# A change to a kernel

A Trainium2 kernel in raw Bass. Each change is traced through the code before it is run; then its result is given, and at the end why.

## The inputs

From the reference program:

~~~python
kernel_name = 'mk_seq_postln_d2_jaxref_r8_3b80ca'
~~~

The reference program's inputs, by name, type and shape:

~~~text
L0_attn_x: float32 [1, 1024, 256]
L0_attn_z: float32 [4, 256, 256]
L0_attn_W_bc: float32 [128, 256]
L0_attn_W_dt: float32 [256, 64]
L0_attn_b_dt: float32 [256]
L0_attn_A_log: float32 [256, 32]
L0_attn_D_param: float32 [256]
L0_ffn_wq_gate: int32 [704, 256]
L0_ffn_s_gate: float32 [704]
L0_ffn_wq_up: int32 [704, 256]
L0_ffn_s_up: float32 [704]
L0_ffn_wq_down: int32 [256, 704]
L0_ffn_s_down: float32 [256]
L1_attn_W_in_states: float32 [512, 256]
L1_attn_W_in_gates: float32 [512, 256]
L1_attn_conv_w: float32 [512, 4]
L1_attn_conv_b: float32 [512]
L1_attn_W_dt: float32 [128, 512]
L1_attn_W_b: float32 [16, 512]
L1_attn_W_c: float32 [16, 512]
L1_attn_W_dtproj: float32 [512, 128]
L1_attn_b_dtproj: float32 [512]
L1_attn_A_log: float32 [512, 16]
L1_attn_D: float32 [512]
L1_attn_W_out: float32 [256, 512]
L1_ffn_ln1_w: float32 [256]
L1_ffn_ln2_w: float32 [256]
L1_ffn_wq: float32 [256, 2048]
L1_ffn_wk: float32 [256, 2048]
L1_ffn_wv: float32 [256, 2048]
L1_ffn_wo: float32 [2048, 256]
L1_ffn_gate_w: float32 [16, 256]
L1_ffn_eg_w: float32 [16, 176, 256]
L1_ffn_eu_w: float32 [16, 176, 256]
L1_ffn_ed_w: float32 [16, 256, 176]
L1_ffn_sg_w: float32 [352, 256]
L1_ffn_su_w: float32 [352, 256]
L1_ffn_sd_w: float32 [256, 352]
~~~

## The kernel

This version passes the check below. Parts that the changes do not touch are left out, as marked.

~~~python
from collections import deque
from contextlib import ExitStack
from dataclasses import dataclass
from functools import partial
import numpy as np
import concourse.bass as bass
from concourse import mybir
ALU = mybir.AluOpType
ACT = mybir.ActivationFunctionType
AX = mybir.AxisListType
F32 = mybir.dt.float32
BF16 = mybir.dt.bfloat16
I32 = mybir.dt.int32
P = 128
TOKENS, DIM = 1024, 256
SIZES = (256, 256, 256, 256)
CHUNKS, LAST = len(SIZES), len(SIZES) - 1
START = [sum(SIZES[:c]) for c in range(CHUNKS)]
T, TB = max(SIZES), max(SIZES) // P
KD = DIM // P
BANK = 512
# ... lines 22 to 29 left out
HEADS, HEAD = 16, 128
EXPERTS, TOPK, EXPERT_I, SHARED_I = 16, 6, 176, 352
MT = EXPERTS * EXPERT_I // P
ST = -(-SHARED_I // P)
# ... lines 34 to 40 stand in the diff
WO_GROUP = 4
GROUPS = [list(range(i, min(i + 2, MT + ST))) for i in range(MT, MT + ST, 2)]
GROUPS += [list(range(i, min(i + 2, MT))) for i in range(0, MT, 2)]
N_GROUPS = len(GROUPS)
SHARED_GROUPS = -(-ST // 2)
ROUTED_GROUPS = N_GROUPS - SHARED_GROUPS
FETCHES = [tile for g in GROUPS for tile in g]
OWN, KV_HALVES, HEAD_SLOT = (0, 4, 5), (1, 2), 3
LENT = 2
# ... lines 50 to 55 stand in the diff
_at = 0
for _name, _n in (("b_dt0", KD), ("A_log0", KD * STATE0), ("D0", KD), ("s_gate", FT), ("s_up", FT),
                  ("s_down", KD), ("conv_w", K1 * TAPS), ("conv_b", K1), ("b_dt1", K1),
                  ("A_log1", K1 * STATE1), ("D1", K1), ("ln1", KD), ("ln2", KD)):
# ... lines 60 to 62 left out
def blocks(c):
    return SIZES[c] // P
# ... lines 65 to 72 left out
SCORED = [(c, h, qb) for c in range(CHUNKS) for h in range(HEADS) for qb in range(blocks(c))]
PRODUCTS = [(c, h, j) for c in range(CHUNKS) for h in range(HEADS) for j in range(key_groups(c))]
class Signal:
    def __init__(self, sem, per, step=1):
        self.sem, self.per, self.step = sem, per, step
    def at(self, c, i=-1):
        return (c * self.per + (i if i >= 0 else self.per + i) + 1) * self.step
class Order:
    def __init__(self, sem):
        self.sem, self.count = sem, 0
    def tick(self):
        self.count += 1
        return self.sem, 1
class Stream:
    def __init__(self, engine):
        self.engine, self.passed = engine, {}
    def wait_ge(self, signal, c, i=-1):
        self.wait_value(signal.sem, signal.at(c, i))
    def wait_value(self, sem, value):
        if value > 0 and self.passed.get(id(sem), 0) < value:
            self.passed[id(sem)] = value
            self.engine.wait_ge(sem, value)
class Idle:
    engine = None
    def nothing(self, *_):
        pass
    load = load_x = dbc = project_dt = softplus_abs = softplus_x = softplus_log = softplus_sum = chore = nothing
    fetch = decay = drive = scan = weigh = carry = add_up = skip0 = skip1 = nothing
    to_tokens = norm_stats = norm_scale = to_channels = ffn_up = ffn_down = hs = nothing
# ... lines 102 to 108 stand in the diff
@dataclass
class Stage:
    run: partial
    parts: tuple
    after: tuple = ()
    gives: tuple = ()
    bank: tuple = ()
    among: tuple = WORK
    until: tuple = ()
    lag: float = 0.2
# ... lines 119 to 125 stand in the diff
    return "dve", sum(0.155 + 0.00104 * n for n in widths)
def act(*widths):
    return "act", sum(0.16 + 0.00086 * n for n in widths)
def pool(*widths):
    return "pool", sum(0.02 + 0.00245 * n for n in widths)
# ... lines 131 to 133 left out
class Lane:
    def __init__(self, stages, bonus=0.0, window=12):
        self.stages, self.bonus, self.window = stages, bonus, window
        self.queue, self.over = deque(), False
    def candidates(self):
        while len(self.queue) < self.window and not self.over:
            stage = next(self.stages, "over")
            if stage == "over":
                self.over = True
            elif stage is None:
                break
            else:
                self.queue.append([stage, 0, 0.0])
        blocked = set()
        for entry in self.queue:
            stage, i, _ = entry
            if stage.parts[i][0] not in blocked:
                yield entry
            blocked.update(engine for engine, _ in stage.parts[i:])
    def emitted(self, entry, over):
        entry[1] += 1
        entry[2] = over
        if entry[1] == len(entry[0].parts):
            self.queue.remove(entry)
class Units:
    def __init__(self, p, reached):
        self.p, self.reached, self.order, self.next = p, reached, [], [(0, 0), (0, 0)]
# ... lines 161 to 279 left out
class Chain:
# ... lines 281 to 285 left out
        p, size, layer = self.p, SIZES[c], min(g, 1)
# ... lines 287 to 293 left out
        before = (("decays", b, layer), ("drives", b, layer)) if b >= 0 else ()
# ... lines 295 to 311 left out
        after = (("out", c - 2),) if j == 2 and c > 1 else ()
# ... lines 313 to 322 left out
        size, n = SIZES[c], blocks(c)
# ... lines 324 to 358 left out
        size, n = SIZES[c], blocks(c)
# ... lines 360 to 365 left out
        yield from self.normalize(c, 2)
    def second(self):
        for c in range(CHUNKS):
# ... lines 369 to 375 stand in the diff
        yield Stage(partial(p.load, i), (DMA,), (("scan", i + 1),), (("in", i),), lag=6.0)
def chore_lane(p):
    for i, us in enumerate((1.8, 1.0, 1.2, 0.5)):
        yield Stage(partial(p.chore, i), (("dve", us),), (("in", (FFN_LOADS if i < 3 else MAMBA_LOADS) - 1),),
                    (("adjusted", i),))
class Attention:
    def __init__(self, p):
        self.p = p
# ... lines 384 to 391 stand in the diff
        if c:
            free = (("raised", c - 1, N_GROUPS - 1),) if r else (("qk_mm", c - 1, HEADS - 1), ("v_mm", c - 1, HEADS - 1))
        yield Stage(partial(p.rms_square, c, r), (act(*[DIM + 200] * n),), (given, *free), (("squared", c, r),),
# ... lines 395 to 399 left out
    def into_heads(self):
        p = self.p
        for c in range(CHUNKS):
            for h in range(HEADS):
                if h == 0:
                    yield from self.rms(c, 0, ("x3", c))
                bc, bh = divmod(c * HEADS + h - 4, HEADS)
# ... lines 407 to 412 left out
    def kv_free(self, c, h):
        bc, bh = divmod(c * HEADS + h - 3, HEADS)
        free = (("av", bc, bh),) if bc >= 0 else ()
# ... lines 416 to 420 left out
    def projections(self):
        p = self.p
        for c in range(CHUNKS):
            size, n = SIZES[c], blocks(c)
            for h in range(HEADS):
# ... lines 426 to 428 left out
                bc, bh = divmod(c * HEADS + h - 2, HEADS)
# ... lines 430 to 433 left out
    def scores(self):
        p = self.p
        for u, (c, h, qb) in enumerate(SCORED):
# ... lines 437 to 440 left out
            bc, bh = divmod(c * HEADS + h - 4, HEADS)
# ... lines 442 to 476 left out
    def results(self):
        p = self.p
        for c in range(CHUNKS):
            n, size = blocks(c), SIZES[c]
            for h in range(HEADS):
                yield Stage(partial(p.invert, c, h), (dve(2),), (("probs", c, h, n - 1),), (("inverse", c, h),))
                bc, bh = divmod(c * HEADS + h - 2, HEADS)
                free = (("aoT", bc, bh),) if bc >= 0 else ()
                yield Stage(partial(p.even_out, c, h), (act(*[HEAD + 100] * n),),
                            (("av", c, h), ("inverse", c, h), *free), (("evened", c, h),))
                bc, bh = divmod(c * HEADS + h - 4, HEADS)
                free = (("x4", bc, bh // WO_GROUP),) if bc >= 0 else ()
                yield Stage(partial(p.turn_out, c, h), (pe_turn(n), act(size)), (("evened", c, h), *free),
                            (("aoT", c, h),), ("out", c, h))
                if h % WO_GROUP == WO_GROUP - 1:
                    g = h // WO_GROUP
                    free = (("out", c - 1),) if c and g == 0 else ()
# ... lines 494 to 509 left out
    def routing(self):
        p = self.p
        for c in range(CHUNKS):
            n, size, last = blocks(c), SIZES[c], ("x4", c, HEADS // WO_GROUP - 1)
            yield from self.rms(c, 1, last)
            yield Stage(partial(p.residual, c), (pool(n * DIM),), (last, ("scaled", c, 1)), (("residual", c),))
            yield Stage(partial(p.route, c), (pe(*[2 * EXPERTS] * 2 * n), dve(32, 32), act(32)), (("hT", c, 1),),
# ... lines 517 to 525 stand in the diff
            for g, tiles in enumerate(GROUPS):
                width = len(tiles) * SIZES[c]
                free = (("down", c, g - 3),) if g >= 3 else ()
                yield Stage(partial(p.up_gate, c, g), (pe(width, width), act(width), dve(width)),
                            (("hT", c, 1), *[("expert", c, FETCH_OF[tile]) for tile in tiles], *free),
                            (("hidden", c, g),), ("moe_gate", c, g), ANY)
                yield Stage(partial(p.up, c, g), (pe(width, width), dve(width)),
                            (("hidden", c, g),), (("raised", c, g),), ("moe_up", c, g), ANY)
    def weighed(self):
        p = self.p
# ... lines 536 to 543 stand in the diff
            n = blocks(c)
            for g, tiles in enumerate(GROUPS):
                done = "raised" if g < SHARED_GROUPS else "weighted"
                yield Stage(partial(p.down, c, g), (pe(*[DIM] * len(tiles) * n),), ((done, c, g),),
                            (("down", c, g),), ("acc", c) if g == 0 else (), until=("moe", c) if g == 0 else ())
            yield Stage(partial(p.finish_sum, c), (("dve", 1.0 + 0.85 * n), POOL_POWER),
                        (("down", c, N_GROUPS - 1), ("residual", c)), (("moe", c), ("out_rstd", c)))
            yield Stage(partial(p.finish, c), (dve(*[DIM] * n),), (("out_rstd", c),), (("out", c),), holder=(c, 2))
            yield Stage(partial(p.store, c), (DMA,), (("out", c),), (("hn", c, 2),), lag=4.0)
EARLIER = {"pe": 0.0, "dve": 0.4, "act": 0.0, "pool": 1.0, "sp": 1.0}
LOADED = {("first",): 5.5}
def weave(p):
# ... lines 556 to 562 left out
    while True:
# ... lines 564 to 592 left out
        _, start, lane, entry, place = best
        stage, i, _ = entry
# ... lines 595 to 608 left out
        over = start + us
# ... lines 610 to 630 left out
        self.bank, self.order, self.users, self.holders = weave(Idle())
# ... lines 632 to 639 left out
def spans(c, j):
    found = []
    for i, kb in enumerate(group_keys(c, j)):
        for qb in queries_of(c, kb):
            lo = i * SIZES[c] + qb * P
# ... lines 645 to 649 left out
def build_program(nc, d, out):
    ctx = ExitStack()
    with ctx:
        def sb(name, shape, dt=F32):
            return ctx.enter_context(nc.sbuf_tensor(name, shape, dt))
        def many(name, n, shape, dt=F32):
            return [sb(f"{name}{i}", shape, dt) for i in range(n)]
        def semaphore(name):
            return ctx.enter_context(nc.semaphore(name))
        def signal(name, per, step=1):
            return Signal(semaphore(name), per, step)
# ... lines 661 to 668 left out
        def bank_of(*use):
            return shared[plan.bank[use]]
        cols = sb("cols", [P, NCOLS])
        ident = sb("ident", [P, P])
# ... lines 673 to 679 stand in the diff
        d0_plus1 = sb("d0_plus1", [P, KD])
        half_d1 = sb("half_d1", [P, K1])
        half_b1 = sb("half_sg", [P, FT])
# ... lines 683 to 696 left out
        def col(name, i=0, rows=P):
            at, _ = COLS[name]
# ... lines 699 to 715 left out
        rows = many("bc_rows", ROWS, [P, 2, T])
# ... lines 717 to 723 left out
        w_o = sb("w_o", [P, HEADS, DIM])
        head_w = many("streamed_w", 4, [P, 3 * DIM])
        kv = many("kv", 3, [P, 2, TOKENS])
        q = many("qT", 2, [P, T])
        probs = many("probs", PROBS, [P, TOKENS])
        pt = many("probsT", 2, [P, 2 * T])
        ao = many("ao", 2, [P, TB, HEAD])
        aot = many("aoT", WO_GROUP, [P, T])
# ... lines 732 to 739 stand in the diff
            if i in OWN:
                return own_w[OWN.index(i)][:, :]
            if i == HEAD_SLOT:
                return head_w[LENT][:, :]
            at = KV_HALVES.index(i) * 3 * DIM
# ... lines 745 to 750 stand in the diff
            at = 2 * n * START[c]
            return bc_dram[layer][at:at + 2 * n * SIZES[c]].rearrange("(n k t) -> n k t", n=n, k=2)
        first_in = semaphore("first_in")
# ... lines 754 to 760 stand in the diff
        halved = Signal(semaphore("halved"), 3)
        adjusted = Signal(semaphore("weights_adjusted"), 4)
        rows_in = [semaphore(f"rows_in{i}") for i in range(len(rows))]
        decayed = semaphore("decayed")
        driven = semaphore("driven")
        scanned = semaphore("scanned")
        weighed = semaphore("weighed")
        carried = semaphore("carried")
        added = semaphore("added")
        summed = semaphore("summed")
        skipped0 = signal("skipped0", KD)
        skipped1 = signal("skipped1", K1)
        x0_in = [Signal(semaphore(f"x0_in{i}"), 1, 16) for i in range(2)]
# ... lines 774 to 819 left out
        kv_in = [semaphore(f"kv_in{i}") for i in range(len(kv))]
# ... lines 821 to 826 left out
        score_mm = semaphore("score_mm")
        neg_max = semaphore("neg_max")
        exped = semaphore("exped")
        inverted = signal("inverted", HEADS)
        turn_mm = semaphore("turn_mm")
        pt_scalar = semaphore("pt_moved_scalar")
        pt_vector = semaphore("pt_moved_vector")
        av_mm = semaphore("av_mm")
# ... lines 835 to 840 left out
        router_mm = signal("router_mm", 1)
        logits_ready = signal("logits_ready", 1)
        logits_exped = signal("logits_exped", 1)
# ... lines 844 to 855 stand in the diff
        final_var = signal("final_var", 1)
        final_rstd = signal("final_rstd", 1)
        final_normed = signal("final_normed", 1)
        written = signal("written", 1, 16)
        def wait_unit(e, sem, c, layer, k=-1):
# ... lines 861 to 868 left out
        def wait_slot_free(e, c, layer, k):
            before = plan.unit[c, layer, k] - len(state)
            if before >= 0:
                bc, bl, bk = plan.order[before]
                if bc == 0:
                    e.wait_value(summed, plan.sum_of[bc, bl, bk] + 1)
                else:
                    e.wait_value(added, plan.add_of[bc, bl, bk + (bk % STATES[bl] == 0)] + 1)
# ... lines 877 to 886 left out
        def wait_rows(e, g):
            e.wait_value(rows_in[g % len(rows)], (g // len(rows) + 1) * 16)
# ... lines 889 to 894 left out
        def wait_scratch(e, *user):
            at = plan.users.index(user)
# ... lines 897 to 928 left out
        def wait_pt_free(e, c, h, j):
            n = turns(c, h, j) - 2
            e.wait_value(av_mm, n)
            e.wait_ge(split_ready, c - 1)
# ... lines 933 to 939 left out
        def wait_kv_free(e, c, h):
            bc, bh = divmod(head(c, h) - len(kv), HEADS)
            if bc < 0:
                return
            e.wait_value(av_mm, turns(bc, bh, key_groups(bc) - 1))
            if bc < LAST:
                e.wait_ge(kv_stored[bh % 2], bc, bh // 2)
            if bh == HEADS - 1:
                for i in KV_HALVES:
                    e.wait_ge(moe_down, bc, last_in(i))
        def wait_probs_free(e, c, h, qb):
            u = scores(c, h, qb) - 1 - len(probs)
            if u >= 0:
                bc, bh, _ = SCORED[u]
                e.wait_value(turn_mm, turns(bc, bh, key_groups(bc) - 1))
        def wait_hn_free(e, *holder):
            at = plan.holders.index(holder)
            if at:
                c, kind = plan.holders[at - 1]
                e.wait_ge((*rms_mm, written)[kind], c)
        def wait_head_w(e, c, h):
# ... lines 961 to 966 stand in the diff
            return t.rearrange("p (a b) -> p a b", b=size)
        class Sync(Idle):
            engine = "sp"
            def __init__(self, e):
                self.e, self.dma = e, e.engine.dma_start
            def begin(self):
                for tile, name in ((cols[:, :], "cols"), (w_bc0[:, :, :], "w_bc0"), (w_dt0[:, :], "w_dt0"),
                                   (ident[:, :], "ident")):
                    self.dma(tile, d[name]).then_inc(first_in, 16)
            def load_x(self, c):
                e, x0 = self.e, x0s[c % 2]
                e.wait_ge(skipped0, c - 2)
                self.dma(x0[:, :, 0:SIZES[c]], d["x0T"][:, :, START[c]:START[c] + SIZES[c]]).then_inc(x0_in[c % 2].sem, 16)
            def load(self, i):
# ... lines 981 to 987 stand in the diff
                    to = words[name][:, :].bitcast(I32)
                else:
                    to = w_dtproj[:, :]
                loaded = ffn_in if i < FFN_LOADS else mamba_in if i < MAMBA_LOADS else moe_in
                self.dma(to, d[name]).then_inc(loaded, 16)
            def fetch(self, g, c, layer, k):
                e = self.e
                e.wait_value(weighed, g - len(rows) + 1)
                e.wait_ge(rows_stored[layer], c)
                src = bc_of(layer, c)[part_of(layer, k)[1]].partition_broadcast(P)
                self.dma(rows[g % len(rows)][:, :, 0:SIZES[c]], src).then_inc(rows_in[g % len(rows)], 16)
            def fetch_head(self, c, h):
                e = self.e
                bc, bh = divmod(head(c, h) - 4, HEADS)
                if bc >= 0:
                    e.wait_ge(qk_mm, bc, bh)
                    e.wait_ge(v_mm, bc, bh)
                if h == LENT:
                    e.wait_ge(moe_down, c - 1, last_in(HEAD_SLOT))
                self.dma(head_w[h % 4][:, :], d["w_head"][h]).then_inc(head_in[h % 4].sem, 16)
            def place(self, c, h):
# ... lines 1009 to 1013 left out
                self.dma(kv[kv_slot(c, h)][:, :, 0:START[c]],
                         kv_dram[h, :, :, 0:START[c]]).then_inc(kv_in[kv_slot(c, h)], 16)
            def fetch_expert(self, c, n):
# ... lines 1017 to 1023 left out
                    if c < LAST:
                        e.wait_ge(kv_stored[(HEADS - 1) % 2], c)
                else:
                    e.wait_ge(qk_mm, c, HEADS - 4 + LENT)
# ... lines 1028 to 1033 stand in the diff
                         hn[:, 0:blocks(c), :]).then_inc(written.sem, 16)
            def end(self):
                for signal_ in (rows_stored[0], rows_stored[1], written):
                    self.e.wait_ge(signal_, LAST)
                for signal_ in kv_stored:
                    self.e.wait_ge(signal_, LAST - 1)
        class Tensor(Idle):
# ... lines 1041 to 1044 left out
            def take_bank(self, i, sem, value):
                if i in self.free:
                    self.e.wait_value(*self.free[i])
                self.free[i] = (sem, value)
                return shared[i]
            def take(self, use, signal_, c, n=-1):
                return self.take_bank(plan.bank[use], signal_.sem, signal_.at(c, n))
            def project(self, to, weights, moving):
                instruction = None
                for k, (weight, m) in enumerate(zip(weights, moving)):
                    instruction = self.matmul(to, weight, m, start=k == 0, stop=k == len(weights) - 1)
                return instruction
# ... lines 1057 to 1061 left out
            def add_up(self, g, c, layer, k):
# ... lines 1063 to 1068 left out
                e.wait_value(weighed, g + 1)
                tiles = slot_of(c, layer, k)
                to = sum_of(c, layer, half)
# ... lines 1072 to 1082 left out
            def project_dt(self, c):
# ... lines 1084 to 1086 left out
                for k in range(KD):
                    mm = self.project(b[:, k * size:(k + 1) * size], [w_dt0[:, k * P:(k + 1) * P]],
                                      [dbc[0:RANK0, 0:size]])
                mm.then_inc(dt_mm.sem, 1)
            def to_tokens(self, c, j):
                self.e.wait_ge((skipped0, ffn_added, mamba_added)[j], c)
                b = self.take(("tok", c, j), normed, c, j)
                src = by_tile(s[:, 0:KD * SIZES[c]], SIZES[c]) if j else sum0[:, :, 0:SIZES[c]]
# ... lines 1095 to 1102 left out
            def ffn_up(self, c, i):
# ... lines 1104 to 1107 left out
                for j, weight in enumerate((w_gate0, w_up0)):
                    mm = self.project(b[0:n, j * size:(j + 1) * size],
# ... lines 1110 to 1179 left out
            def make_qk(self, c, h):
# ... lines 1181 to 1184 left out
                for j in range(2):
                    mm = self.project(b[:, j * size:(j + 1) * size],
# ... lines 1187 to 1189 left out
            def score(self, c, h, qb):
# ... lines 1191 to 1196 left out
                sides, to = score_bank(c, h, qb)
# ... lines 1198 to 1200 left out
                for at in range(0, n_keys, BANK):
                    upto = min(at + BANK, n_keys)
# ... lines 1203 to 1214 left out
            def apply(self, c, h, j):
# ... lines 1216 to 1222 left out
                for i, kb in enumerate(group_keys(c, j)):
                    for qb in queries_of(c, kb):
                        at = i * SIZES[c] + qb * P
                        mm = self.matmul(b[:, qb * HEAD:(qb + 1) * HEAD], moving[:, at:at + P],
                                         tile[:, 1, kb * HEAD:(kb + 1) * HEAD], start=kb == 0 and qb == 0,
                                         stop=kb == START[c] // P + qb, skip_group_check=True)
                mm.then_inc(av_mm, 1)
            def turn_out(self, c, h):
                self.e.wait_ge(ao_ready, c, h)
                b = self.take(("out", c, h), aot_ready, c, h)
                self.turned(b, [(tb * P, ao[h % 2][:, tb, :]) for tb in range(blocks(c))]).then_inc(out_mm.sem, 1)
            def project_out(self, c, g):
                e = self.e
                e.wait_ge(aot_ready, c, (g + 1) * WO_GROUP - 1)
                e.wait_value(moe_in, MOE_IN)
                b = self.take(("wo", c, g), x4_ready, c, g)
                heads = range(g * WO_GROUP, (g + 1) * WO_GROUP)
                for tb in range(blocks(c)):
                    mm = self.project(b[:, tb * DIM:(tb + 1) * DIM],
                                      [aot[head(c, h) % len(aot)][:, tb * P:(tb + 1) * P] for h in heads],
                                      [w_o[:, h, :] for h in heads])
                mm.then_inc(wo_mm.sem, 1)
            def route(self, c):
                e, hT = self.e, hTs[1]
                e.wait_ge(hT_ready[1], c)
                e.wait_value(moe_in, MOE_IN)
                b = self.take(("route", c), logits_ready, c)
                for tb in range(blocks(c)):
                    mm = self.project(b[:, tb * EXPERTS:(tb + 1) * EXPERTS],
                                      [hT[:, k, tb * P:(tb + 1) * P] for k in range(KD)],
                                      [w_router[:, k, :] for k in range(KD)])
                mm.then_inc(router_mm.sem, 1)
# ... lines 1255 to 1263 stand in the diff
                e.wait_ge(hT_ready[1], c)
                for i, tile in enumerate(GROUPS[g]):
                    n = FETCH_OF[tile]
                    wait_expert_w(e, c, n)
                    weight = slot(c, n)
                    mm = self.project(b[:, i * size:(i + 1) * size],
                                      [weight[:, (j * KD + k) * P:(j * KD + k + 1) * P] for k in range(KD)],
                                      [hT[:, k, 0:size] for k in range(KD)])
                return mm
            def up_gate(self, c, g):
                b = self.take(("moe_gate", c, g), moe_gated, c, g)
                self.hidden(b, c, g, 0).then_inc(moe_gate_mm.sem, 1)
# ... lines 1276 to 1291 stand in the diff
                    e.wait_ge(moe_up, c, g)
                else:
                    e.wait_ge(moe_weighed, c, g - SHARED_GROUPS)
                if g == 0:
                    self.take(("acc", c), moe_added, c)
                b = bank_of("acc", c)
                for i, tile in enumerate(GROUPS[g]):
                    n = FETCH_OF[tile]
                    for tb in range(blocks(c)):
                        at = i * size + tb * P
                        mm = self.matmul(b[:, tb * DIM:(tb + 1) * DIM], hh[g % len(hh)][:, at:at + P],
# ... lines 1303 to 1305 left out
                mm.then_inc(moe_down.sem, 1)
        class Scalar(Idle):
# ... lines 1308 to 1310 left out
            def begin(self):
                self.e.wait_value(first_in, FIRST_IN)
                for tile, name, n in ((a0, "A_log0", STATE0), (a1, "A_log1", STATE1)):
                    at, size = COLS[name]
                    self.activation(tile[:, :, :], cols[:, at:at + size].rearrange("p (k n) -> p k n", n=n),
                                    ACT.Exp).then_inc(a_raised.sem, 1)
            def decay(self, g, c, layer, k):
# ... lines 1318 to 1321 left out
                if before >= 0:
# ... lines 1323 to 1325 left out
                    else:
                        e.wait_value(weighed, before + 1)
                to = unit_bank(g, size)
# ... lines 1329 to 1446 left out
            def make_qk(self, c, h):
# ... lines 1448 to 1450 left out
                bc, bh = divmod(head(c, h) - len(q), HEADS)
# ... lines 1452 to 1457 left out
                if c < LAST:
# ... lines 1459 to 1464 left out
                    self.dma(kv_dram[h, :, :, START[c]:START[c] + size],
                             tile[:, :, START[c]:START[c] + size]).then_inc(kv_stored[h % 2].sem, 16)
# ... lines 1467 to 1475 left out
            def turn(self, c, h, j):
# ... lines 1477 to 1481 left out
                src, dst = bank_of("turn", c, h, j), pt_of(c, h, j)
# ... lines 1483 to 1485 left out
            def even_out(self, c, h):
# ... lines 1487 to 1489 left out
                e.wait_ge(out_mm, *divmod(head(c, h) - len(ao), HEADS))
# ... lines 1491 to 1494 left out
            def turn_out(self, c, h):
                e, g = self.e, head(c, h)
                e.wait_ge(out_mm, c, h)
                bc, bh = divmod(g - len(aot), HEADS)
                e.wait_ge(wo_mm, bc, bh // WO_GROUP)
                self.activation(aot[g % len(aot)][:, 0:SIZES[c]], bank_of("out", c, h)[:, 0:SIZES[c]],
                                ACT.Copy).then_inc(aot_ready.sem, 1)
            def route(self, c):
                e, ex = self.e, route[:, 0, 0:blocks(c), :]
                e.wait_ge(logits_ready, c)
                self.activation(ex, ex, ACT.Exp).then_inc(logits_exped.sem, 1)
# ... lines 1506 to 1514 stand in the diff
                if g >= len(hh):
                    e.wait_ge(moe_down, c, g - len(hh))
                else:
                    e.wait_ge(moe_down, c - 1)
                self.activation(hh[g % len(hh)][:, 0:upto], bank_of("moe_gate", c, g)[:, 0:upto], ACT.Tanh,
                                scale=0.5).then_inc(moe_tanh.sem, 1)
        class Vector(Idle):
# ... lines 1522 to 1526 left out
            def settle(self):
                self.e.wait_value(self.order.sem, self.order.count)
            def begin(self):
# ... lines 1530 to 1534 left out
                memset(route[:, :, :, :], 0.0).then_inc(zeroed.sem, 1)
                for i, tile in enumerate((a0, a1)):
                    e.wait_ge(a_raised, 0, i)
                    self.ts(tile[:, :, :], tile[:, :, :], -1.0, None, ALU.mult).then_inc(a_ready.sem, 1)
                e.wait_value(first_in, FIRST_IN)
                at = {name: slice(lo, lo + n) for name, (lo, n) in COLS.items()}
                self.ts(d0_plus1[:, :], cols[:, at["D0"]], 1.0, None, ALU.add).then_inc(a_ready.sem, 1)
                self.ts(half_d1[:, :], cols[:, at["D1"]], 0.5, None, ALU.mult).then_inc(halved.sem, 1)
                self.ts(half_b1[:, :], cols[:, at["s_gate"]], 0.5, None, ALU.mult).then_inc(halved.sem, 1)
                self.stt(gate_up[:, :], cols[:, at["s_gate"]], 0.5, cols[:, at["s_up"]], ALU.mult,
                         ALU.mult).then_inc(halved.sem, 1)
                e.wait_ge(zeroed, 0)
            def chore(self, i):
                e = self.e
                if i < 3:
                    e.wait_value(ffn_in, FFN_IN)
# ... lines 1551 to 1553 left out
                elif i == 3:
                    e.wait_value(mamba_in, MAMBA_IN)
# ... lines 1556 to 1691 left out
            def gate(self, c, g):
                e, size = self.e, SIZES[c]
                to = gate[:, 2 * g:2 * g + 2, 0:size]
# ... lines 1695 to 1703 left out
            def project_y(self, c):
                e, upto, size = self.e, KD * SIZES[c], SIZES[c]
# ... lines 1706 to 1709 left out
            def rms_mean(self, c, r):
                e, st, n = self.e, stats_b[r], blocks(c)
                e.wait_ge(squared[r], c)
                self.ts(st[:, 0:n, 1], st[:, 0:n, 0], 1.0 / DIM, RMS_EPS, ALU.mult, ALU.add).then_inc(mean_sq[r].sem, 1)
# ... lines 1714 to 1719 left out
            def score(self, c, h, qb):
# ... lines 1721 to 1724 left out
                e.wait_ge(ao_ready, *divmod(head(c, h) - len(soft), HEADS))
# ... lines 1726 to 1731 left out
            def turn(self, c, h, j):
# ... lines 1733 to 1737 left out
                src, dst = bank_of("turn", c, h, j), pt_of(c, h, j)
# ... lines 1739 to 1741 left out
            def project_out(self, c, g):
                e, n = self.e, blocks(c)
                e.wait_ge(wo_mm, c, g)
                if g == 0:
                    e.wait_ge(final_normed, c - 1)
                else:
# ... lines 1748 to 1763 stand in the diff
                self.settle()
                self.tt(ex, logits, self.over(c, small[0]), ALU.subtract).then_inc(logits_ready.sem, 1)
# ... lines 1766 to 1772 stand in the diff
                self.settle()
                e.engine.reciprocal(small[1], small[1]).then_inc(*self.order.tick())
                self.settle()
                tt(prob, ex, self.over(c, small[1]), ALU.mult).then_inc(*self.order.tick())
                mine = prob.unsqueeze(3).to_broadcast(pairs_shape)
                other = prob.unsqueeze(2).to_broadcast(pairs_shape)
# ... lines 1779 to 1783 left out
                e.wait_value(moe_in, MOE_IN)
                self.settle()
                tt(above, other, mine, ALU.is_gt).then_inc(*self.order.tick())
                tt(equal, other, mine, ALU.is_equal).then_inc(*self.order.tick())
                self.settle()
                tt(equal, equal, before, ALU.mult).then_inc(*self.order.tick())
                self.settle()
                tt(above, above, equal, ALU.add).then_inc(*self.order.tick())
                self.settle()
# ... lines 1793 to 1799 stand in the diff
                self.settle()
                tt(chosen, prob, keep, ALU.mult).then_inc(*self.order.tick())
                self.settle()
                total(small[2], chosen, AX.X).then_inc(*self.order.tick())
# ... lines 1804 to 1819 stand in the diff
                e.wait_ge(moe_tanh, c, g)
                self.stt(to, to, 1.0, bank_of("moe_gate", c, g)[:, 0:upto], ALU.add,
                         ALU.mult).then_inc(moe_gated.sem, 1)
            def up(self, c, g):
                e, upto = self.e, len(GROUPS[g]) * SIZES[c]
                to = hh[g % len(hh)][:, 0:upto]
                e.wait_ge(moe_gated, c, g)
                e.wait_ge(moe_up_mm, c, g)
                self.stt(to, bank_of("moe_up", c, g)[:, 0:upto], 0.5, to, ALU.mult, ALU.mult).then_inc(moe_up.sem, 1)
            def weigh_up(self, c, g):
                if g < SHARED_GROUPS:
                    return
# ... lines 1832 to 1839 stand in the diff
                e.wait_ge(residual, c)
                self.tt(flat(x4[:, 0:n, :]), bank_of("acc", c)[:, 0:n * DIM], flat(x3[c % 2][:, 0:n, :]),
                        ALU.add).then_inc(moe_added.sem, 1)
                e.wait_ge(moe_added, c)
                self.statistics([x4[:, tb, :] for tb in range(n)], st).then_inc(final_var.sem, 1)
            def finish(self, c):
# ... lines 1846 to 1849 left out
                self.scaled([hn[:, tb, :] for tb in range(n)], x, st).then_inc(final_normed.sem, 1)
        class Pool(Idle):
# ... lines 1852 to 1854 left out
            def drive(self, g, c, layer, k):
# ... lines 1856 to 1859 left out
                self.tt(drive[g % len(drive)][:, :, 0:size], w_of(layer, c)[:, PAIR * half:PAIR * (half + 1), 0:size],
                        rows_of(g, c, 0), ALU.mult).then_inc(driven, 1)
            def add_up(self, g, c, layer, k):
# ... lines 1863 to 1865 left out
                e.wait_value(weighed, g + 1)
                to = sum_of(c, layer, half)
# ... lines 1868 to 1878 left out
                self.tt(to, so_far, slot_of(c, layer, k), ALU.add).then_inc(added, 1)
# ... lines 1880 to 1908 left out
def tiles_of(a, rows=P):
# ... lines 1910 to 1913 left out
def columns(a):
    t = tiles_of(a)
    return t.reshape(P, -1)
def halves(a):
    bits = np.ascontiguousarray(a, np.float32).view(np.uint32)
    bits = ((bits + 0x7FFF + ((bits >> 16) & 1)) >> 16).astype(np.uint16)
    return np.ascontiguousarray(bits).view(np.int32)
def kernel(**inputs):
# ... lines 1922 to 1933 left out
    def moe_tiles(gate, up, down):
        def in_tiles(w):
            w = tiles_of(w)
            return w.reshape(P, -1, KD, P).transpose(1, 3, 2, 0).reshape(-1, P, KD * P)
        return np.concatenate([in_tiles(gate), in_tiles(up), tiles_of(down).swapaxes(0, 1)], axis=2)
    w_moe = np.concatenate([
# ... lines 1940 to 1947 stand in the diff
    earlier = np.tile((e[None, :] < e[:, None]).astype(np.float32).reshape(1, -1), (P, 1))
    arrays = {
        "x0T": tiles_of(a["L0_attn_x"][0].T),
        "cols": np.concatenate([columns(per_partition[n]) for n in COLS], axis=1),
        "w_bc0": tiles_of(a["L0_attn_W_bc"].T),
        "w_dt0": a["L0_attn_W_dt"].T,
# ... lines 1954 to 1959 left out
        "w_out1": tiles_of(a["L1_attn_W_out"].T),
        "w_router": tiles_of(a["L1_ffn_gate_w"].T),
        "w_head": qkv,
        "w_o": tiles_of(a["L1_ffn_wo"]),
        "w_moe": w_moe,
        "ident": np.eye(P, dtype=np.float32),
# ... lines 1966 to 1972 stand in the diff
    dram = {k: nc.dram_tensor(f"in_{k}", list(v.shape), mybir.dt.from_np(v.dtype), kind="ExternalInput").ap()
            for k, v in arrays.items()}
    out = nc.dram_tensor("out", [TOKENS, DIM], F32, kind="ExternalOutput").ap()
    build_program(nc, dram, out)
    r = run(nc, [{f"in_{k}": v for k, v in arrays.items()}], core_ids=[0])
    return r.results[0]["out"].reshape(1, TOKENS, DIM)
~~~

## The check

Each version is built for the chip and then run in the instruction-level simulator with its race detector on. The run must end, and the outputs must be finite and agree with the reference within bounds. A version can fail by a data race, a semaphore race, a deadlock, NaN or inf, wrong values, a read of memory that it has not written, or a refusal by the build. The simulator fills memory that was never written with NaN and refuses most reads of bytes that still belong to an earlier tile.

## Change 1, to the kernel above

~~~diff
--- before.py
+++ after.py
@@ -34,7 +34,6 @@
 LN_EPS, RMS_EPS = 1e-5, 1e-6
 SCALE = 1.0 / float(np.sqrt(np.float32(HEAD)))
 MASKED = -1e9
-PARTS = 3
 UNITS = (STATE0, STATE1 * HALVES1)
 STATES = (STATE0, STATE1)
 SCAN_BANKS, DRIVES, SLOTS, ROWS, PROBS = 3, 3, 3, 5, 4
@@ -50,6 +49,11 @@
 DEPTH = len(OWN) + len(KV_HALVES) + 1
 GROUP_OF = [g for g, tiles in enumerate(GROUPS) for _ in tiles]
 FETCH_OF = {tile: n for n, tile in enumerate(FETCHES)}
+CW = 2
+CW_ROWS = [[(i, e, max(e * EXPERT_I - tile * P, 0), min((e + 1) * EXPERT_I - tile * P, P))
+            for i, tile in enumerate(tiles) for e in range(EXPERTS)
+            if e * EXPERT_I < (tile + 1) * P and (e + 1) * EXPERT_I > tile * P]
+           for tiles in GROUPS[SHARED_GROUPS:]]
 def last_in(slot):
     return GROUP_OF[max(range(slot, len(FETCHES), DEPTH))]
 COLS = {}
@@ -102,7 +106,7 @@
     conv_taps = conv_silu = x_proj = project_delta = gate = gate_y = project_y = nothing
     fetch_head = rms_square = rms_mean = rms_scale = rms_turn = residual = place = make_v = make_qk = nothing
     score = invert = turn = apply = even_out = turn_out = project_out = nothing
-    fetch_expert = store = route = route_rank = route_pick = turn_weights = up_gate = up = weigh_up = down = nothing
+    fetch_expert = fetch_weights = store = route = route_rank = route_pick = turn_weights = up_gate = up = weigh_up = down = nothing
     finish_sum = finish = nothing
 SCORES, WORK, WIDE, ANY = ((0,), (1,)), ((2,), (3,), (4,)), ((0, 1),), ((0,), (1,), (2,), (3,), (4,))
 SCANS, WIDE_SCANS = ((5,), (6,), (7,)), ((5, 6),)
@@ -119,7 +123,7 @@
     user: tuple = ()
     holder: tuple = ()
 def pe(*columns):
-    return "pe", sum(0.018 + 0.00175 * n for n in columns)
+    return "pe", sum(0.025 + 0.0019 * n for n in columns)
 def pe_turn(n):
     return "pe", 0.13 * n
 def dve(*widths):
@@ -369,7 +373,7 @@
             yield from self.between(c)
             yield from self.behind(c)
 LOADS = ("wq_gate", "wq_up", "wq_down", "w_in1", "w_x1", "w_dtproj", "w_out1", "w_router", "earlier", "mask_b",
-         "ident_b", "spread_b", "w_o")
+         "ident_b", "w_o")
 FFN_LOADS, MAMBA_LOADS = 3, 7
 def load_lane(p):
     for i in range(len(LOADS)):
@@ -384,8 +388,9 @@
     def lanes(self):
         return [Lane(self.into_heads(), 0.4, 8), Lane(self.projections(), 0.4, 8), Lane(self.scores(), 0.5, 6),
                 Lane(self.products(), 0.6, 8), Lane(self.results(), 0.7, 8), Lane(self.experts(), 0.3, 2),
-                Lane(self.routing(), 0.8, 8), Lane(self.hidden(), 0.5, 6), Lane(self.weighed(), 0.6, 4),
-                Lane(self.sums(), 0.7, 6)]
+                Lane(self.routing(), 0.8, 8), Lane(self.weights(), 0.8, 2),
+                Lane(self.hidden(), 0.5, 6),
+                Lane(self.weighed(), 0.6, 4), Lane(self.sums(), 0.7, 6)]
     def rms(self, c, r, given):
         p, size, n = self.p, SIZES[c], blocks(c)
         free = ()
@@ -517,9 +522,17 @@
                         (("logits", c),), ("route", c))
             yield Stage(partial(p.route_rank, c), (dve(32, 2, 32, *[512] * n * 2),),
                         (("logits", c), ("av", c, HEADS - 1)), (("ranked", c),))
-            yield Stage(partial(p.route_pick, c), (dve(512, *[40] * 10),), (("ranked", c),), (("split", c),))
+            yield Stage(partial(p.route_pick, c), (dve(512, *[40] * 5),), (("ranked", c),), (("split", c),))
             yield Stage(partial(p.turn_weights, c), (pe(40 * n), act(size)), (("split", c),), (("cwT", c),),
-                        ("weights", c), ANY)
+                        ("weights", c), ANY, lag=2.5)
+    def weights(self):
+        p = self.p
+        for c in range(CHUNKS):
+            for r, rows in enumerate(CW_ROWS):
+                bc, br = divmod(c * ROUTED_GROUPS + r - CW, ROUTED_GROUPS)
+                free = (("weighted", bc, SHARED_GROUPS + br),) if bc >= 0 else ()
+                yield Stage(partial(p.fetch_weights, c, r), (("sp", 0.1 * len(rows)),), (("cwT", c), *free),
+                            (("cw", c, r),), lag=4.0)
     def hidden(self):
         p = self.p
         for c in range(CHUNKS):
@@ -536,8 +549,8 @@
         for c in range(CHUNKS):
             for g in range(SHARED_GROUPS, N_GROUPS):
                 width = len(GROUPS[g]) * SIZES[c]
-                yield Stage(partial(p.weigh_up, c, g), (pe(width // 2), dve(width)), (("cwT", c), ("raised", c, g)),
-                            (("weighted", c, g),), ("moe_weigh", c, g), ANY)
+                yield Stage(partial(p.weigh_up, c, g), (dve(width),),
+                            (("cw", c, g - SHARED_GROUPS), ("raised", c, g)), (("weighted", c, g),))
     def sums(self):
         p = self.p
         for c in range(CHUNKS):
@@ -673,7 +686,6 @@
         ident_b = sb("ident_b", [P, P], BF16)
         mask_b = sb("mask_b", [P, P], BF16)
         earlier = sb("earlier", [P, EXPERTS * EXPERTS], BF16)
-        spread_b = sb("spread_b", [PARTS * EXPERTS, MT * P], BF16)
         neg_half = sb("neg_half", [P, TB])
         a0 = sb("a0", [P, KD, STATE0])
         a1 = sb("a1", [P, K1, STATE1])
@@ -732,8 +744,8 @@
         soft = many("soft", 4, [P, 3, TB])
         hh = many("hh", 3, [P, 2 * T])
         route = sb("route", [P, 8, TB, EXPERTS])
-        cw_b = sb("cw_b", [P, TB, PARTS * EXPERTS], BF16)
-        cwT_b = sb("cwT_b", [PARTS * EXPERTS, T], BF16)
+        cwT = sb("cwT", [EXPERTS, T])
+        cw_rows = many("cw_rows", CW, [P, 2, T])
         own_w = many("expert_w", len(OWN), [P, 3 * DIM])
         def slot(c, n):
             i = n % DEPTH
@@ -745,6 +757,7 @@
             return flat(kv[kv_slot(c, HEADS - 1)][:, :, :])[:, at:at + 3 * DIM]
         bc_dram = [nc.dram_tensor(f"bc_rows_{i}", [2 * TOKENS * n], F32, kind="Internal").ap()
                    for i, n in enumerate(STATES)]
+        cw_dram = nc.dram_tensor("cw", [EXPERTS, TOKENS], F32, kind="Internal").ap()
         kv_dram = nc.dram_tensor("kv_past", [HEADS, P, 2, TOKENS], F32, kind="Internal").ap()
         def bc_of(layer, c):
             n = STATES[layer]
@@ -754,7 +767,7 @@
         ffn_in = semaphore("ffn_in")
         mamba_in = semaphore("mamba_in")
         moe_in = semaphore("moe_in")
-        FIRST_IN, FFN_IN, MAMBA_IN, MOE_IN = 4 * 16, 3 * 16, 4 * 16, 6 * 16
+        FIRST_IN, FFN_IN, MAMBA_IN, MOE_IN = 4 * 16, 3 * 16, 4 * 16, 5 * 16
         zeroed = Signal(semaphore("zeroed"), 5)
         a_raised = Signal(semaphore("a_raised"), 2)
         a_ready = Signal(semaphore("a_ready"), 3)
@@ -844,12 +857,13 @@
         split_ready = signal("split_ready", 1)
         cwT_mm = signal("cwT_mm", 1)
         cw_ready = signal("cw_ready", 1)
+        cw_stored = signal("cw_stored", 1, 16)
+        cw_in = [semaphore(f"cw_in{i}") for i in range(CW)]
         moe_gate_mm = signal("moe_gate_mm", N_GROUPS)
         moe_up_mm = signal("moe_up_mm", N_GROUPS)
         moe_tanh = signal("moe_tanh", N_GROUPS)
         moe_gated = signal("moe_gated", N_GROUPS)
         moe_up = signal("moe_up", N_GROUPS)
-        weigh_mm = signal("weigh_mm", ROUTED_GROUPS)
         moe_weighed = signal("moe_weighed", ROUTED_GROUPS)
         moe_down = signal("moe_down", N_GROUPS)
         moe_added = signal("moe_added", 1)
@@ -961,6 +975,15 @@
             e.wait_ge(head_in[h % 4], c, h // 4)
         def wait_expert_w(e, c, n):
             e.wait_ge(slot_in[n % DEPTH], c, n // DEPTH)
+        def cw_loads(c, r):
+            n = c * ROUTED_GROUPS + r
+            return sum(len(CW_ROWS[i % ROUTED_GROUPS]) for i in range(n % CW, n + 1, CW))
+        def cw_at(c, r):
+            return (c * ROUTED_GROUPS + r) % CW
+        def routing_of(c):
+            n = blocks(c)
+            return [route[:, i, 0:n, :] for i in range(5)] + [[route[:, 6, i, 0:n] for i in range(TB)]
+                                                              + [route[:, 7, i, 0:n] for i in range(TB)]]
         def flat(t):
             return t.rearrange("p a b -> p (a b)")
         def by_tile(t, size):
@@ -981,7 +1004,7 @@
                 name = LOADS[i]
                 whole = {"wq_gate": wq_gate, "wq_up": wq_up, "wq_down": wq_down, "w_in1": w_in1, "w_x1": w_x1,
                          "w_out1": w_out1, "w_router": w_router, "w_o": w_o}
-                words = {"earlier": earlier, "mask_b": mask_b, "ident_b": ident_b, "spread_b": spread_b}
+                words = {"earlier": earlier, "mask_b": mask_b, "ident_b": ident_b}
                 if name in whole:
                     to = whole[name][:, :, :]
                 elif name in words:
@@ -1028,6 +1051,14 @@
                     e.wait_ge(v_mm, c, HEADS - 4 + LENT)
                     e.wait_ge(moe_down, c - 1, last_in(i))
                 self.dma(slot(c, n), d["w_moe"][FETCHES[n]]).then_inc(slot_in[i].sem, 16)
+            def fetch_weights(self, c, r):
+                e, at = self.e, cw_at(c, r)
+                bc, br = divmod(c * ROUTED_GROUPS + r - CW, ROUTED_GROUPS)
+                e.wait_ge(moe_weighed, bc, br)
+                e.wait_ge(cw_stored, c)
+                for i, expert, lo, hi in CW_ROWS[r]:
+                    src = cw_dram[expert, START[c]:START[c] + SIZES[c]].partition_broadcast(hi - lo)
+                    self.dma(cw_rows[at][lo:hi, i, 0:SIZES[c]], src).then_inc(cw_in[at], 16)
             def store(self, c):
                 self.e.wait_ge(final_normed, c)
                 self.dma(out[START[c]:START[c] + SIZES[c], :].rearrange("(a p) d -> p a d", p=P),
@@ -1255,9 +1286,9 @@
             def turn_weights(self, c):
                 self.e.wait_ge(split_ready, c)
                 b = self.take(("weights", c), cw_ready, c)
-                to = b[0:PARTS * EXPERTS, 0:SIZES[c] // 2].bitcast(BF16)
+                _, _, _, _, cw, _ = routing_of(c)
                 for tb in range(blocks(c)):
-                    mm = self.transpose(to[:, tb * P:(tb + 1) * P], cw_b[:, tb, :], ident_b[:, :])
+                    mm = self.transpose(b[0:EXPERTS, tb * P:(tb + 1) * P], cw[:, tb, :], ident[:, :])
                 mm.then_inc(cwT_mm.sem, 1)
             def hidden(self, b, c, g, j):
                 e, size, hT = self.e, SIZES[c], hTs[1]
@@ -1276,16 +1307,6 @@
             def up(self, c, g):
                 b = self.take(("moe_up", c, g), moe_up, c, g)
                 self.hidden(b, c, g, 1).then_inc(moe_up_mm.sem, 1)
-            def weigh_up(self, c, g):
-                if g < SHARED_GROUPS:
-                    return
-                size = SIZES[c]
-                self.e.wait_ge(cw_ready, c)
-                b = self.take(("moe_weigh", c, g), moe_weighed, c, g - SHARED_GROUPS)
-                for i, tile in enumerate(GROUPS[g]):
-                    mm = self.project(b[:, i * size:(i + 1) * size], [spread_b[:, tile * P:(tile + 1) * P]],
-                                      [cwT_b[:, 0:size]])
-                mm.then_inc(weigh_mm.sem, 1)
             def down(self, c, g):
                 e, size = self.e, SIZES[c]
                 if g < SHARED_GROUPS:
@@ -1506,9 +1527,11 @@
             def turn_weights(self, c):
                 e, size = self.e, SIZES[c]
                 e.wait_ge(cwT_mm, c)
-                e.wait_ge(weigh_mm, c - 1)
-                src = bank_of("weights", c)[0:PARTS * EXPERTS, 0:size // 2].bitcast(BF16)
-                self.activation(cwT_b[:, 0:size], src, ACT.Copy).then_inc(cw_ready.sem, 1)
+                e.wait_ge(cw_stored, c - 1)
+                self.activation(cwT[:, 0:size], bank_of("weights", c)[0:EXPERTS, 0:size],
+                                ACT.Copy).then_inc(cw_ready.sem, 1)
+                e.wait_ge(cw_ready, c)
+                self.dma(cw_dram[:, START[c]:START[c] + size], cwT[:, 0:size]).then_inc(cw_stored.sem, 16)
             def up_gate(self, c, g):
                 e, upto = self.e, len(GROUPS[g]) * SIZES[c]
                 e.wait_ge(moe_gate_mm, c, g)
@@ -1748,16 +1771,12 @@
                     e.wait_ge(x4_ready, c, g - 1)
                 x, b = (x4 if g else x3[c % 2]), bank_of("wo", c, g)
                 self.tt(flat(x4[:, 0:n, :]), b[:, 0:n * DIM], flat(x[:, 0:n, :]), ALU.add).then_inc(x4_ready.sem, 1)
-            def routing(self, c):
-                n = blocks(c)
-                return [route[:, i, 0:n, :] for i in range(5)] + [[route[:, 6, i, 0:n] for i in range(TB)]
-                                                                  + [route[:, 7, i, 0:n] for i in range(TB)]]
             def over(self, c, a):
                 return a.unsqueeze(2).to_broadcast([P, blocks(c), EXPERTS])
             def route(self, c):
                 e, n = self.e, blocks(c)
                 logits = bank_of("route", c)[:, 0:n * EXPERTS].rearrange("p (a b) -> p a b", b=EXPERTS)
-                ex, _, _, _, _, small = self.routing(c)
+                ex, _, _, _, _, small = routing_of(c)
                 e.wait_ge(router_mm, c)
                 e.wait_ge(split_ready, c - 1)
                 e.engine.reduce_max(small[0], logits, AX.X).then_inc(*self.order.tick())
@@ -1766,7 +1785,7 @@
             def route_rank(self, c):
                 e, tt, n = self.e, self.tt, blocks(c)
                 pairs_shape = [P, n, EXPERTS, EXPERTS]
-                ex, prob, keep, _, _, small = self.routing(c)
+                ex, prob, keep, _, _, small = routing_of(c)
                 total = e.engine.reduce_sum
                 e.wait_ge(logits_exped, c)
                 total(small[1], ex, AX.X).then_inc(*self.order.tick())
@@ -1793,7 +1812,7 @@
                 total(keep, above, AX.X).then_inc(*self.order.tick())
             def route_pick(self, c):
                 e, tt, ts, n = self.e, self.tt, self.ts, blocks(c)
-                _, prob, keep, chosen, cw, small = self.routing(c)
+                _, prob, keep, chosen, cw, small = routing_of(c)
                 total = e.engine.reduce_sum
                 self.settle()
                 ts(keep, keep, TOPK - 0.5, None, ALU.is_lt).then_inc(*self.order.tick())
@@ -1804,16 +1823,7 @@
                 self.settle()
                 e.engine.reciprocal(small[3], small[2]).then_inc(*self.order.tick())
                 self.settle()
-                tt(cw, chosen, self.over(c, small[3]), ALU.mult).then_inc(*self.order.tick())
-                for part in range(PARTS):
-                    here = cw_b[:, 0:n, part * EXPERTS:(part + 1) * EXPERTS]
-                    self.settle()
-                    if part < PARTS - 1:
-                        self.copy(here, cw).then_inc(*self.order.tick())
-                        self.settle()
-                        tt(cw, cw, here, ALU.subtract).then_inc(*self.order.tick())
-                    else:
-                        self.copy(here, cw).then_inc(split_ready.sem, 1)
+                tt(cw, chosen, self.over(c, small[3]), ALU.mult).then_inc(split_ready.sem, 1)
             def up_gate(self, c, g):
                 e, upto = self.e, len(GROUPS[g]) * SIZES[c]
                 to = hh[g % len(hh)][:, 0:upto]
@@ -1832,8 +1842,11 @@
                 e, upto = self.e, len(GROUPS[g]) * SIZES[c]
                 to = hh[g % len(hh)][:, 0:upto]
                 e.wait_ge(moe_up, c, g)
-                e.wait_ge(weigh_mm, c, g - SHARED_GROUPS)
-                self.tt(to, to, bank_of("moe_weigh", c, g)[:, 0:upto], ALU.mult).then_inc(moe_weighed.sem, 1)
+                r = g - SHARED_GROUPS
+                e.wait_value(cw_in[cw_at(c, r)], 16 * cw_loads(c, r))
+                size = SIZES[c]
+                self.tt(by_tile(to, size), by_tile(to, size), cw_rows[cw_at(c, r)][:, 0:len(GROUPS[g]), 0:size],
+                        ALU.mult).then_inc(moe_weighed.sem, 1)
             def finish_sum(self, c):
                 e, st, n = self.e, stats_b[2], blocks(c)
                 e.wait_ge(moe_down, c)
@@ -1940,8 +1953,6 @@
         moe_tiles(a["L1_ffn_eg_w"].reshape(-1, DIM), a["L1_ffn_eu_w"].reshape(-1, DIM),
                   a["L1_ffn_ed_w"].swapaxes(1, 2).reshape(-1, DIM)),
         moe_tiles(a["L1_ffn_sg_w"], a["L1_ffn_su_w"], a["L1_ffn_sd_w"].T)])
-    owner = np.arange(MT * P) // EXPERT_I
-    spread = np.tile((np.arange(EXPERTS)[:, None] == owner[None, :]).astype(np.float32), (PARTS, 1))
     token = np.arange(P)
     mask = np.where(token[None, :] > token[:, None], np.float32(MASKED), np.float32(0))
     e = np.arange(EXPERTS)
@@ -1966,7 +1977,6 @@
         "ident_b": halves(np.eye(P, dtype=np.float32)),
         "mask_b": halves(mask),
         "earlier": halves(earlier),
-        "spread_b": halves(spread),
     }
     arrays = {k: np.ascontiguousarray(v) for k, v in arrays.items()}
     nc = bacc.Bacc("TRN2", target_bir_lowering=False, num_devices=1, dynamic_dma_scratch_size=1024)
~~~

### Trace

1. The hunks in order.
   - `PARTS` goes; `CW = 2` and `CW_ROWS` come.
   - `Idle` gains `fetch_weights`, and the `pe` cost changes.
   - `LOADS` loses `spread_b`.
   - A `weights` lane is added; `route_pick`, `turn_weights` and `weigh_up` stages change.
   - SBUF `spread_b`, `cw_b`, `cwT_b` leave; `cwT` [16,256] and two `cw_rows` [128,2,256] arrive, with DRAM `cw` [16,1024].
   - `MOE_IN` becomes 5*16.
   - `cw_stored` and `cw_in[0..1]` replace `weigh_mm`.
   - Helpers `cw_loads`, `cw_at`, `routing_of` are added.
   - Sync gains `fetch_weights`; Tensor transposes fp32 `cw` and loses `weigh_up`; Scalar copies and stores `cwT`.
   - Vector raises `split_ready` on the `cw` product and multiplies by `cw_rows`.
   - Host data drops `spread`.

2. `MOE_IN`. `LOADS` now has 12 names and `MAMBA_LOADS` is 7. Indices 7 to 11 are w_router, earlier, mask_b, ident_b, w_o: five DMAs, 80. The constant agrees.

3. Space per partition. Removed: 22*128*2 = 5632, 2*48*2 = 192, 256*2 = 512, total 6336. Added: 256*4 = 1024 and 2*2*256*4 = 4096, total 5120. SBUF use shrinks by 1216 bytes.

4. Does `CW_ROWS` cover every row? MT = 16*176/128 = 22, ST = 3, so there are 2 shared and 11 routed groups, N_GROUPS = 13. Tile 0: expert 0, rows 0:128. Tile 1: expert 0 rows 0:48, expert 1 rows 48:128. Tile 11 starts at 1408 = 8*176: only expert 8, 0:128. Tile 21 covers 2688..2815: expert 15 begins at 2640, so rows 0:128. Each tile's pieces join without a gap, and the mapping equals the removed `owner = arange // EXPERT_I`. Both halves of `cw_rows` are wholly written for 256 columns, as every routed group has two tiles.

5. Can the wait on `cw_in` be met too early? Several DMAs share one semaphore, which the Trainium skill's DMA page warns about: partial completions of a later transfer can fill an earlier count. Group n = c*11+r uses slot n%2. n=0 has tile 0 with one piece and tile 1 with two: 3 loads, wait 48. n=2 adds its own loads in slot 0. Its fetch first passes `e.wait_ge(moe_weighed, bc, br)` for n=0, and that increment follows the Vector wait for all 48. At n=11 (c=1, r=0) `divmod(9, 11)` gives (0, 9), moe_weighed value 10, the tenth group, which is n=9 in slot 1. The sum for n=11 runs i = 1,3,5,7,9,11, with `CW_ROWS[0]` at the end: matching the true order in slot 1. For the last, n=43, the predecessor is 41: (3, 8), value 42. Only one group's loads are ever in flight per slot, and the full total is awaited. The first two uses give nonpositive values (-2 yields at = -1) and need no wait. Total loads per chunk are 22 plus 14 crossings = 36; a slot ends near 72*16 = 1152.

6. Overwrite of `cw_rows` under the Vector read: `moe_weighed` is attached to the `tt` that reads it, so the same wait closes it.

7. DRAM path. Scalar waits `cwT_mm`, writes `cwT`, increments `cw_ready`, waits `cw_ready` c, then starts the store with `cw_stored` +16. Sync waits `cw_stored` c = 16(c+1) before any read. For the next chunk Scalar waits `cw_stored` c-1 before rewriting `cwT`, so the store has read it, and just one store is in flight. Chunks use separate columns of `cw`.

8. Transpose operands. `cw[:, tb, :]` is [128,16] fp32, `ident` [128,128] fp32, output `b[0:16, tb*128:...]` fp32, 256 columns in one bank. TensorE reads SBUF and writes PSUM. Nothing accumulates between the two transposes. Bank reuse goes by `take(..., cw_ready, c)`, raised by the Scalar read of `bank_of("weights", c)[0:EXPERTS, ...]`. `ident` is loaded among `first_in`; Tensor's wait for it stands in unprinted lines.

9. `cw` is now read by TensorE rather than only by Vector: what stops `route_pick(c+1)` overwriting route[:,4] during the transpose? `route(c+1)` waits only `split_ready` c, which precedes the transpose. But Vector's `weigh_up(c, g)` waits `cw_in`, which follows `cw_stored`, `cw_ready`, `cwT_mm`. Does it precede route_pick(c+1)? `project_out(c+1, 0)` on Vector waits `final_normed` c; that follows `moe_down` c, which waits the last `moe_weighed` c. Routing of c+1 needs x4 of c+1. So the transpose is complete before the rewrite.

10. `split_ready` raised earlier: it also releases pt scratch through `wait_pt_free`. The `cw` product follows `settle()` after all earlier ticks, including `above` and `equal`, so the scratch reads have finished. `small[3]` and `chosen` are read by that very instruction. The transpose waits `split_ready` c, covering the write of `cw`.

11. Removed `weigh_mm`: it guarded the bank read (gone), `cwT_b` reuse (replaced by `cw_stored`) and the Vector multiply (replaced by `cw_in`). `down` still waits `moe_weighed`. `cw_ready` still has its Scalar increment, and no printed line waits on `weigh_mm`.

12. Could Sync's queue block for ever? `fetch_weights` declares `("cwT", c)` and `("weighted", bc, SHARED_GROUPS+br)`, the same events it waits on. `weigh_up` declares `("cw", c, r)` and `raised`. An order that emits a stage after its named events holds no cycle: group 2's fetch waits for group 0's weighing, whose fetch and expert load come earlier. The store sits on Scalar, before `cwT` is given. The body of `weave` is left out.

13. Shapes of the multiply: `by_tile(to, 256)` is [128,2,256] and `cw_rows[...][:, 0:2, 0:256]` matches, all SBUF fp32. The broadcast source is [hi-lo, 256] against `[lo:hi, i, 0:256]`. Scalar already issues DMA through `self.dma` in `make_qk`. `routing_of` closes over the SBUF tensor `route`, not the methods of that name.

14. No fault remains in the printed lines. The riskiest new access is TensorE's read of `cw` against the next chunk's write, closed by `e.wait_ge(final_normed, c - 1)` with the chain through `cw_in`. Next is the shared `cw_in`, closed by the `moe_weighed` wait in `fetch_weights`. The forecast is a pass, with small doubt from the unprinted scheduler.

Verdict before the run: it passes the check (chance of passing: 89 in 100).

### Result

The version passed the check. It also gave the right result on a Trainium2 chip.

## Why change 1 passed

A near version deadlocked:

~~~text
DeadlockException: Deadlock detected!
simulate(): machine quiescent with 22 timeline(s) still parked — deadlock:
  core 0 I-13591: parked on SemWait { wait: SyncWait { sync_type: semaphore, id: 116, ant_name: Some("scanned"), wait_mode: sem_ge_imm, wait_value: Some(96), wait_reg: None }, receive_overhead_ns: 35 }
  core 0 I-1608: parked on SemWait { wait: SyncWait { sync_type: semaphore, id: 103, ant_name: Some("moe_in"), wait_mode: sem_ge_imm, wait_value: Some(96), wait_reg: None }, receive_overhead_ns: 12 }
[cut]
~~~

From that version to this one:

~~~diff
--- before.py
+++ after.py
@@ -768,5 +768,5 @@
         mamba_in = semaphore("mamba_in")
         moe_in = semaphore("moe_in")
-        FIRST_IN, FFN_IN, MAMBA_IN, MOE_IN = 4 * 16, 3 * 16, 4 * 16, 6 * 16
+        FIRST_IN, FFN_IN, MAMBA_IN, MOE_IN = 4 * 16, 3 * 16, 4 * 16, 5 * 16
         zeroed = Signal(semaphore("zeroed"), 5)
         a_raised = Signal(semaphore("a_raised"), 2)
~~~

The easiest place to break is the count behind `moe_in`. Removing `"spread_b"` from `LOADS` leaves 12 names, and `MAMBA_LOADS` is 7. Five loads therefore raise `moe_in`: w_router, earlier, mask_b, ident_b and w_o. Each adds 16, so it ends at 80. `FIRST_IN, FFN_IN, MAMBA_IN, MOE_IN = 4 * 16, 3 * 16, 4 * 16, 5 * 16` asks for exactly that.

The near version differs only in `6 * 16`. Its message shows I-1608 parked on `moe_in` at 96, a value that five loads cannot reach. The lines `e.wait_value(moe_in, MOE_IN)` in `score`, `project_out`, `route` and `route_rank` all ask for that value; `wait_value` emits only the first such wait on each engine, and that one could never pass. The message does not say which one I-1608 is. I-13591, parked on `scanned` at 96, is likely a downstream waiter; the cut message does not prove it. The rule comes from the code: a wait may not exceed the sum of its increments.

The new shared semaphores `cw_in` also hold. `e.wait_ge(moe_weighed, bc, br)` keeps one group's loads in flight per slot, and `cw_loads` asks for their full total. The DMA page supports waiting for every completion.

The trace in hindsight. The forecast was right. Step 2 decided it: five loads make 80. Step 9 is false in "`route(c+1)` waits only `split_ready` c": `route` first has `e.wait_ge(router_mm, c)`. Its conclusion stands, since Vector's `cw_in` waits come before its own `final_normed`. The other numbers recount correctly, including 36 loads a chunk, 48 for the first wait, value 42 at n=43 and 1216 bytes saved. Step 8 left Tensor's wait for `ident` to unprinted lines, and step 12 left the emission order to the body of `weave`. The pass settles both for the simulator, and the chip run gave the right result.

To carry over. When a change removes a load whose completion is counted on a shared semaphore, recount the remaining increments and compare them with every constant waited for.
